# The two-buffer loop helper, extended to run a lagging step, and all five engine streams rewritten on top of it

A Trainium2 kernel in raw Bass, reviewed for correctness before it was run.

## The reference

~~~python
import numpy as np
import jax
import jax.numpy as jnp
def _softmax(x, axis=-1):
    return jax.nn.softmax(x, axis=axis)
def _gelu(x):
    return jax.nn.gelu(x, approximate=True)
def _silu(x):
    return jax.nn.silu(x)
def _sigmoid(x):
    return jax.nn.sigmoid(x)
def _layernorm(x, axis=-1, eps=1e-05):
    m = jnp.mean(x, axis=axis, keepdims=True)
    v = jnp.var(x, axis=axis, keepdims=True)
    return (x - m) / jnp.sqrt(v + eps)
def _scatter_add(tgt, idx, src, axis=0):
    return tgt.at[idx].add(src)
def _segment_sum(src, seg, n):
    return jax.ops.segment_sum(src, seg, n)
kernel_name = 'mk_gnn_preln_d1_gnn_r8_5bf8d1'
def setup_inputs(seed: int=0):
    np.random.seed(seed)
    _w = jnp.asarray
    def _rec_inputs():
        import jax
        import jax.numpy as jnp
        _gk = jax.random.key(seed)
        x = -0.000202 + 1 * jax.random.normal(jax.random.fold_in(_gk, 1), (12500, 128), jnp.float32)
        src = jax.random.randint(jax.random.fold_in(_gk, 2), (400000,), 0, 12500, jnp.int32)
        dst = jnp.minimum((12500 * jax.random.uniform(jax.random.fold_in(_gk, 3), (400000,)) ** 2.0).astype(jnp.int32), 99999)
        _o = jnp.argsort(dst, stable=True)
        src = src[_o]
        dst = dst[_o]
        edge_attr_64 = 0.000155561 + 1.00019 * jax.random.normal(jax.random.fold_in(_gk, 11), (400000, 64), jnp.float32)
        return (x, src, dst, edge_attr_64)
    x, src, dst, edge_attr_64 = _rec_inputs()
    def _L0_gnn_setup():
        import jax, jax.numpy as jnp
        import numpy as np
        N_NODES, N_EDGES = (6250, 75000)
        NODE_DIM, EDGE_DIM = (128, 64)
        H, HD = (4, 32)
        key = jax.random.key(seed)
        k = jax.random.split(key, 6)
        node_features = jax.random.normal(k[0], (N_NODES, NODE_DIM), jnp.float32)
        edge_indices = jax.random.randint(k[1], (2, N_EDGES), 0, N_NODES, jnp.int32)
        edge_features = jax.random.normal(k[2], (N_EDGES, EDGE_DIM), jnp.float32)
        W_node = jax.random.normal(k[3], (H * HD, NODE_DIM), jnp.float32) / np.sqrt(NODE_DIM).astype(np.float32)
        W_edge = jax.random.normal(k[4], (H * HD, EDGE_DIM), jnp.float32) / np.sqrt(EDGE_DIM).astype(np.float32)
        a = jax.random.normal(k[5], (H, 3 * HD), jnp.float32)
        return {'node_features': node_features, 'edge_indices': edge_indices, 'edge_features': edge_features, 'W_node': W_node, 'W_edge': W_edge, 'a': a}
    _L0_gnn_all = _L0_gnn_setup()
    _L0_gnn_in = {k: v for k, v in _L0_gnn_all.items() if k in ('W_node', 'W_edge', 'a')}
    del _L0_gnn_all
    return {'x': x, 'src': src, 'dst': dst, 'edge_attr_64': edge_attr_64, 'L0_gnn_W_node': _L0_gnn_in['W_node'], 'L0_gnn_W_edge': _L0_gnn_in['W_edge'], 'L0_gnn_a': _L0_gnn_in['a']}
def reference(x, src, dst, edge_attr_64, L0_gnn_W_node, L0_gnn_W_edge, L0_gnn_a):
    import jax
    import jax.numpy as jnp
    def _L0_gnn_ref(node_features, edge_indices, edge_features, W_node, W_edge, a):
        import jax, jax.numpy as jnp
        import numpy as np
        N_NODES, N_EDGES = (6250, 75000)
        NODE_DIM, EDGE_DIM = (128, 64)
        H, HD = (4, 32)
        num_nodes = node_features.shape[0]
        num_edges = edge_indices.shape[1]
        h = (node_features @ W_node.T).reshape(num_nodes, H, HD)
        e = (edge_features @ W_edge.T).reshape(num_edges, H, HD)
        src, tgt = (edge_indices[0], edge_indices[1])
        h_src = h[src]
        h_tgt = h[tgt]
        att_in = jnp.concatenate([h_src, h_tgt, e], axis=-1)
        att = jnp.sum(att_in * a, axis=-1)
        att = jnp.where(att > 0, att, 0.2 * att)
        m = jnp.maximum(jax.ops.segment_max(att, tgt, num_segments=num_nodes), 0.0)
        ex = jnp.exp(att - m[tgt])
        ones = jnp.ones((num_edges,), node_features.dtype)
        deg = jax.ops.segment_sum(ones, tgt, num_segments=num_nodes)
        denom = jax.ops.segment_sum(ex, tgt, num_segments=num_nodes) + (num_edges - deg)[:, None] * jnp.exp(-m)
        w = ex / denom[tgt]
        h_prime = jax.ops.segment_sum(w[:, :, None] * h_src, tgt, num_segments=num_nodes)
        return h_prime.reshape(num_nodes, H * HD)
    edge_index = jnp.stack([src, dst])
    h = jnp.maximum(_layernorm(x, axis=-1), 0.0)
    x = x + _L0_gnn_ref(h, edge_index, edge_attr_64, L0_gnn_W_node, L0_gnn_W_edge, L0_gnn_a)
    return x
_drawn_inputs = setup_inputs
def setup_inputs(seed=0):
    import zlib
    import numpy as np
    out = dict(_drawn_inputs(seed))
    spreads = {}
    factors = {}
    for name, (base, spread) in spreads.items():
        noise = np.random.default_rng([zlib.crc32(name.encode()), seed]).standard_normal(out[name].shape)
        drawn = base * np.exp(spread * noise) if base else spread * noise
        out[name] = jnp.asarray(drawn.astype(out[name].dtype))
    for name, factor in factors.items():
        out[name] = (out[name] * factor).astype(out[name].dtype)
    return out
~~~

## The kernel before

This version passed the check below.

Parts that the change does not touch are left out, as marked.

~~~python
from contextlib import ExitStack
import concourse.bass as bass
from concourse import mybir
F32 = mybir.dt.float32
I32 = mybir.dt.int32
ALU = mybir.AluOpType
ACT = mybir.ActivationFunctionType
AX_X = mybir.AxisListType.X
P = 128
CHUNK = 25
SLOTS = CHUNK + 1
GROUP = 7
OUT_GROUP = 14
PROBES = 10
EPS = 1e-5
SLOPE = 0.2
def gnn_kernel(nc, x, src, dst_runs, dst, run_heads, run_edges, feats, w_node, w_node_t, w_edge, a_cols, out):
    E, N, D = dst.shape[0] * dst.shape[1], out.shape[0], out.shape[1]
    H = 4
    HD = D // H
    FE = w_edge.shape[1]
    RUN = E // P
    T = RUN // CHUNK
    PAIRS = SLOTS // 2
    KT = N // P
    HW = HD + 1
    W = H * HW
    RW = W + H
    HEADS, HEAD = run_heads.shape[1], dst.shape[1]
    assert RUN == T * CHUNK and T % 2 == 1 and N == KT * P and KT % (2 * GROUP) == 0
    table = nc.dram_tensor("table", (N, W), F32).ap()
    tgt_table = nc.dram_tensor("tgt_table", (N, H), F32).ap()
    dst_f = nc.dram_tensor("dst_f", (HEADS, HEAD), F32).ap()
    first_edge = nc.dram_tensor("first_edge", (N, 1), I32).ap()
    seeds = nc.dram_tensor("seeds", (E + N, H), F32).ap()
    running = nc.dram_tensor("running", (E + P, RW), F32).ap()
# ... lines 37 to 45 left out
    with ExitStack() as ctx:
        def sb(name, shape, dt=F32):
            return ctx.enter_context(nc.sbuf_tensor(name, shape, dt))
        def sem(name):
            return ctx.enter_context(nc.semaphore(name))
# ... lines 51 to 142 left out
        banks = ctx.enter_context(nc.psum_tensor("banks", [P, 8, 512], F32))
# ... lines 144 to 150 left out
        counted, pieces, piece_ready, probe_in, probed = sem("counted"), sem("pieces"), sem("piece_ready"), pair("probe_in"), sem("probed")
        x_in, x_stats, x_aggr, x_var, x_dev, x_rstd, x_normed = pair("x_in"), sem("x_stats"), sem("x_aggr"), sem("x_var"), sem("x_dev"), sem("x_rstd"), sem("x_normed")
        transposed, ht_ready, projected, tab_ready, table_out, tgt_kept = pair("transposed"), sem("ht_ready"), sem("projected"), sem("tab_ready"), pair("table_out"), sem("tgt_kept")
        tgt_out, node_step, nodes_placed, first_out = sem("tgt_out"), sem("node_step"), sem("nodes_placed"), sem("first_out")
        edge_step, tail_diag, tail_spread, same_ready, tail_ready, tail_end_in, tail_step = (
            sem("edge_step"), sem("tail_diag"), sem("tail_spread"), sem("same_ready"), sem("tail_ready"), sem("tail_end_in"), sem("tail_step"))
        run_seed_in, staged, seed_out, seeds_ready = sem("run_seed_in"), sem("staged"), pair("seed_out"), sem("seeds_ready")
        src_in, dstc_in, seed_in, feat_in, rows_in = pair("src_in"), pair("dstc_in"), pair("seed_in"), pair("feat_in"), pair("rows_in")
        carries, scores_ready, kept, seeded, tgt_filled, added, scored, leaked, floored, topped = (
# ... lines 160 to 169 left out
            sem("last_staged"), pair("fin_in"), pair("xg_in"), sem("fin_step"), sem("fin_exp_in"), sem("fin_exp"), sem("fin_free"),
            sem("y_ready"), pair("y_out"))
        block = ctx.enter_context(nc.Block())
        def at_least(eng, s, value):
            if not (isinstance(value, int) and value <= 0):
                eng.wait_ge(s, value)
        def pairwise(eng, n, step):
            step(0, 0, 0)
            with eng.Fori(0, (n - 1) // 2) as j:
                step(2 * j + 1, 1, j)
                step(2 * j + 2, 0, j + 1)
        NG = KT // GROUP
        NS = (KT + 2) // PROBES
        NO = KT // OUT_GROUP
        assert NG % 2 == 0 and NS % 2 == 0 and NO % 2 == 1 and NS * PROBES == KT + 2
        @block.sync
        def _(sp):
            sp.dma_start(dst_all, dst_v).then_inc(dst_in, 16)
            sp.dma_start(heads_i[:, :], run_heads).then_inc(heads_in, 16)
            sp.dma_start(wn[:, :], w_node).then_inc(weights_in, 16)
            sp.dma_start(wc[:, 0:W].rearrange("p (h w) -> p h w", h=H)[:, :, 0:HD],
                         w_node_t.rearrange("p (h w) -> p h w", h=H)).then_inc(weights_in, 16)
            for half in range(2):
# ... lines 193 to 197 left out
            sp.wait_ge(zeros_set, 1)
            for half in range(2):
                sp.dma_start(seeds_v[:, half * (RUN * H // 2):(half + 1) * (RUN * H // 2)], zeros).then_inc(seeds_zeroed, 16)
            def load_x(g, b, before):
                at_least(sp, transposed[b], before)
                sp.dma_start(xg[:, b, :, :], x_v[:, bass.ds(g * (GROUP * D), GROUP * D)].rearrange("p (k d) -> p k d", k=GROUP)).then_inc(x_in[b], 16)
            def store_rows(g, b):
                sp.wait_ge(tab_ready, g + 1)
                sp.dma_start(table_v[:, bass.ds(g * GROUP, GROUP), :], tab[:, b, :, 0:W]).then_inc(table_out[b], 16)
            load_x(0, 0, 0)
            load_x(1, 1, 0)
            with sp.Fori(0, NG // 2 - 1) as j:
                store_rows(2 * j, 0)
                load_x(2 * j + 2, 0, j + 1)
                store_rows(2 * j + 1, 1)
                load_x(2 * j + 3, 1, j + 1)
            store_rows(NG - 2, 0)
            store_rows(NG - 1, 1)
            sp.wait_ge(tgt_kept, NG)
            sp.dma_start(tgt_table_v, tgt_all[:, :, :].rearrange("p k h -> p (k h)")).then_inc(tgt_out, 16)
            sp.wait_ge(nodes_placed, 1)
            sp.dma_start(first_edge_v, fe_i[:, :]).then_inc(first_out, 16)
            sp.wait_ge(run_seed_in, 16)
            for b in range(2):
                sp.wait_ge(seed_out[b], 16 * GROUP * NG // 2)
            sp.dma_start(seeds_v[:, 0:H], run_seed[:, :]).then_inc(seeds_ready, 16)
            sp.wait_ge(seeds_ready, 16)
            def store_running(t, b):
                sp.wait_ge(dump_ready, t + 1)
                sp.dma_start(running_v[:, bass.ds(t * (CHUNK * RW), CHUNK * RW)],
                             dump[:, b, :, :].rearrange("p c w -> p (c w)")).then_inc(dumped[b], 16)
            def load_chunk(t, b, before):
                at_least(sp, terms_ready, t - 1)
                sp.dma_start(src_c[:, b, :], src[:, bass.ds(t * CHUNK, CHUNK)]).then_inc(src_in[b], 16)
                sp.dma_start(dst_c[:, b, :], dst_runs[:, bass.ds(t * CHUNK, SLOTS)]).then_inc(dstc_in[b], 16)
                sp.dma_start(seed_c[:, b, :, :], seeds_v[:, bass.ds(t * (CHUNK * H), CHUNK * H)].rearrange("p (c h) -> p c h", h=H)).then_inc(seed_in[b], 16)
                sp.dma_start(feat_c[:, b, :, :].rearrange("p i e -> p (i e)"), feats[bass.ds(t * P, P), :]).then_inc(feat_in[b], 16)
            load_chunk(0, 0, 0)
            load_chunk(1, 1, 0)
            with sp.Fori(0, (T - 3) // 2) as j:
                load_chunk(2 * j + 2, 0, j + 1)
                store_running(2 * j, 0)
                load_chunk(2 * j + 3, 1, j + 1)
                store_running(2 * j + 1, 1)
            load_chunk(T - 1, 0, (T - 1) // 2)
            for t in range(T - 3, T):
                store_running(t, t % 2)
            def load_x_again(g, b, before):
                at_least(sp, y_ready, g - 1)
                sp.dma_start(x_g[:, b, :, :], x_v[:, bass.ds(g * (OUT_GROUP * D), OUT_GROUP * D)].rearrange("p (k d) -> p k d", k=OUT_GROUP)).then_inc(xg_in[b], 16)
            def store_y(g, b):
                sp.wait_ge(y_ready, g + 1)
                sp.dma_start(out_v[:, bass.ds(g * (OUT_GROUP * D), OUT_GROUP * D)], y_g[:, b, :, :].rearrange("p k d -> p (k d)")).then_inc(y_out[b], 16)
            sp.wait_ge(terms_ready, T)
            load_x_again(0, 0, 0)
            load_x_again(1, 1, 0)
            with sp.Fori(0, (NO - 3) // 2) as j:
                load_x_again(2 * j + 2, 0, j + 1)
                store_y(2 * j, 0)
                load_x_again(2 * j + 3, 1, j + 1)
                store_y(2 * j + 1, 1)
            load_x_again(NO - 1, 0, (NO - 1) // 2)
            for g in range(NO - 3, NO):
                store_y(g, g % 2)
            sp.wait_ge(y_out[0], 16 * ((NO + 1) // 2))
            sp.wait_ge(y_out[1], 16 * (NO // 2))
        @block.gpsimd
        def _(pool):
            def gather(to, rows_of, idx):
                return pool.indirect_dma_start(to, None, rows_of, bass.IndirectOffsetOnAxis(ap=idx, axis=0))
            def scatter(rows_of, idx, values):
                return pool.indirect_dma_start(rows_of, bass.IndirectOffsetOnAxis(ap=idx, axis=0), values, None)
            pool.iota(node_i[:, :], pattern=[[1, KT + 2]], base=0, channel_multiplier=KT).then_inc(node_iota, 1)
            pool.iota(run_spare_i[:, :], pattern=[[0, 1]], base=E, channel_multiplier=1).then_inc(node_iota, 1)
            pool.memset(ident[:, :], 0.0).then_inc(ident_zero, 1)
            pool.memset(ones[:, :], 1.0).then_inc(ones_set, 1)
            pool.wait_ge(ident_zero, 1)
            pool.affine_select(out=ident[:, :], in_=ident[:, :], compare_op=ALU.not_equal, fill=1.0, base=0,
                               pattern=[[-1, P]], channel_multiplier=1).then_inc(ident_set, 1)
            pool.wait_ge(dst_f_out, 16)
            with pool.Fori(0, NS // 2) as j:
                for b in range(2):
                    pool.wait_ge(piece_ready, 2 * j + b + 1)
                    pool.sem_inc(pool_past, 1)
                    for i in range(PROBES):
                        gather(probe_rows[b][:, i, :], dst_f, piece_i[:, b, i:i + 1]).then_inc(probe_in[b], 16)
            pool.wait_ge(edges_in, 16)
            pool.wait_ge(tgt_out, 16)
            gather(run_seed[:, :], tgt_table, re_i[:, 0:1]).then_inc(run_seed_in, 16)
            pool.wait_ge(seeds_zeroed, 32)
            with pool.Fori(0, NG // 2) as j:
                for b in range(2):
                    pool.wait_ge(staged, 2 * (2 * j + b + 1))
                    pool.sem_inc(pool_past, 1)
                    for i in range(GROUP):
                        scatter(seeds, seed_idx[:, b, i:i + 1], seed_val[:, b, i, :]).then_inc(seed_out[b], 16)
            pool.wait_ge(first_out, 16)
            pool.wait_ge(tail_ready, 1)
            gather(tail_end_i[:, :], first_edge, tail_next_i[:, :]).then_inc(tail_end_in, 16)
            for b in range(2):
                pool.wait_ge(table_out[b], 16 * NG // 2)
            def gather_chunk(t, b, before):
                pool.wait_ge(src_in[b], 16 * (before + 1))
                pool.sem_inc(pool_past, 1)
                for c in range(CHUNK):
                    gather(rows[:, b, c, :], table, src_c[:, b, c:c + 1]).then_inc(rows_in[b], 16)
            pairwise(pool, T, gather_chunk)
            pool.wait_ge(dumped[0], 16 * ((T + 1) // 2))
            pool.wait_ge(dumped[1], 16 * (T // 2))
            pool.wait_ge(tail_step, 3)
            gather(tail_row[:, :], running[0:E, :], tail_last_i[:, :]).then_inc(tail_row_in, 16)
            pool.wait_ge(merged_ready, 1)
            scatter(running, tail_put_i[:, :], merged[:, :]).then_inc(merged_out, 16)
            pool.wait_ge(merged_out, 16)
            def gather_last(g, b, before):
                pool.wait_ge(last_staged, g + 1)
                at_least(pool, y_ready, g - 1)
                pool.sem_inc(pool_past, 1)
                for i in range(OUT_GROUP):
                    gather(fin_rows[:, b, i, :], running[0:E, :], last_idx[:, b, i:i + 1]).then_inc(fin_in[b], 16)
            pairwise(pool, NO, gather_last)
        @block.tensor
        def _(pe):
            pe.wait_ge(weights_in, 16 * 5)
            pe.wait_ge(spread_a, H)
            pe.matmul(banks[:, 7, 0:2 * H], wn[:, :], ab[:, 0:2, :].rearrange("p j h -> p (j h)"), start=True, stop=True).then_inc(vectors, 1)
            pe.matmul(banks[:, 7, 2 * H:3 * H], we2[:, :, :].rearrange("p a f -> p (a f)"), ab[:, 2, :], start=True, stop=True).then_inc(vectors, 1)
            pe.wait_ge(tail_diag, 1)
            pe.wait_ge(ones_set, 1)
            pe.matmul(banks[:, 6, 0:P], ones[:, :], diag[:, 0, :], start=True, stop=True).then_inc(tail_spread, 1)
            pe.wait_ge(ident_set, 1)
            pe.wait_ge(weights_ready, 3)
            pe.wait_ge(same_ready, 1)
            with pe.Fori(0, NG // 2) as j:
                for b in range(2):
                    g = 2 * j + b
                    pe.wait_ge(x_normed, g + 1)
                    pe.wait_ge(ht_ready, 2 * g)
                    for i in range(GROUP):
                        at = banks[:, 2 * b + i // 4, (i % 4) * P:(i % 4 + 1) * P]
                        last = pe.transpose(at, xg[:, b, i, :], ident[:, :])
                    last.then_inc(transposed[b], 1)
                    pe.wait_ge(ht_ready, 2 * g + 2)
                    pe.wait_ge(tab_ready, g)
                    for i in range(GROUP):
                        last = pe.matmul(banks[:, 4 + i // 2, (i % 2) * RW:(i % 2 + 1) * RW], ht[:, i * P:(i + 1) * P], wc[:, :],
                                         start=True, stop=True)
                    last.then_inc(projected, 1)
            pe.wait_ge(tab_ready, NG)
            def score_chunk(t, b, before):
                pe.wait_ge(feat_in[b], 16 * (before + 1))
                for i in range(PAIRS):
                    last = pe.matmul(banks[:, b, i * 2 * H:(i + 1) * 2 * H], feat_c[:, b, i, :],
                                     wscore[:, :, :].rearrange("p a h -> p (a h)"), start=True, stop=True)
                last.then_inc(scores_ready, 1)
            pairwise(pe, T, score_chunk)
            pe.wait_ge(gmax_diag, 1)
            pe.matmul(banks[:, 2, :], ones[:, :], diag[:, :, :].rearrange("p h q -> p (h q)"), start=True, stop=True).then_inc(gmax_spread, 1)
            pe.wait_ge(tail_scaled, 1)
            pe.matmul(banks[:, 3, 0:W], same[:, :], tail_s[:, :, :].rearrange("p h w -> p (h w)"), start=True, stop=True).then_inc(tail_sums, 1)
        @block.scalar
        def _(act):
            act.wait_ge(dst_in, 16)
            act.activation(dst_all_f, dst_all, ACT.Copy).then_inc(dst_float, 1)
            def deviation(g):
                act.wait_ge(x_var, g + 1)
                act.activation(dev[:, :], var[:, :], ACT.Sqrt).then_inc(x_dev, 1)
            def relu(g, b, before):
                act.wait_ge(transposed[b], before + 1)
                at_least(act, projected, g)
                flat = banks[:, 2 * b:2 * b + 2, :].rearrange("p a n -> p (a n)")
                act.activation(ht[:, 0:4 * P], flat[:, 0:4 * P], ACT.Relu).then_inc(ht_ready, 1)
                act.activation(ht[:, 4 * P:GROUP * P], flat[:, 4 * P:GROUP * P], ACT.Relu).then_inc(ht_ready, 1)
            deviation(0)
            with act.Fori(0, NG // 2 - 1) as j:
                relu(2 * j, 0, j)
                deviation(2 * j + 1)
                relu(2 * j + 1, 1, j)
                deviation(2 * j + 2)
            relu(NG - 2, 0, NG // 2 - 1)
            deviation(NG - 1)
            relu(NG - 1, 1, NG // 2 - 1)
            act.wait_ge(nodes_placed, 3)
            act.wait_ge(tgt_kept, NG)
            with act.Fori(0, NG // 2) as j:
                for b in range(2):
                    g = 2 * j + b
                    act.wait_ge(seed_out[b], 16 * GROUP * j)
                    act.activation(seed_idx[:, b, :], seed_at[:, bass.ds(g * GROUP, GROUP)], ACT.Copy).then_inc(staged, 1)
                    act.activation(seed_val[:, b, :, :], tgt_all[:, bass.ds(g * GROUP, GROUP), :], ACT.Copy).then_inc(staged, 1)
            def exps(t, b):
                act.wait_ge(expo_ready, t + 1)
                act.activation(expd[:, :, :, :], expo[:, :, :, :], ACT.Exp).then_inc(exps_ready, 1)
            def widen(t, b):
                act.wait_ge(fade_ready, t + 1)
                at_least(act, summed, t - 1)
                act.activation(fade_w[:, b, :, :, :], fade[:, b, :, None, :].to_broadcast([P, H, HW, SLOTS]), ACT.Copy).then_inc(fade_wide, 1)
            def carry(t, b):
                act.wait_ge(summed, t)
                act.activation(terms[:, :, :, 0], sums[:, 1 - b, :, :, CHUNK], ACT.Copy).then_inc(carried, 1)
            def empty(t, b, before):
                act.wait_ge(summed, t + 1)
                at_least(act, dumped[b], 16 * before)
                act.activation(dump[:, b, :, 0:W].rearrange("p c (h w) -> p h w c", h=H), sums[:, b, :, :, 1:SLOTS], ACT.Copy)
                act.activation(dump[:, b, :, W:RW].rearrange("p c h -> p h c"), top[:, b, :, 1:SLOTS], ACT.Copy).then_inc(dump_ready, 1)
            exps(0, 0)
            widen(0, 0)
            with act.Fori(0, (T - 1) // 2) as j:
                exps(2 * j + 1, 1)
                widen(2 * j + 1, 1)
                carry(2 * j + 1, 1)
                empty(2 * j, 0, j)
                exps(2 * j + 2, 0)
                widen(2 * j + 2, 0)
                carry(2 * j + 2, 0)
                empty(2 * j + 1, 1, j)
            empty(T - 1, 0, (T - 1) // 2)
            act.wait_ge(tail_max, 1)
            act.activation(ge[:, :, :], gd[:, :, :], ACT.Exp).then_inc(tail_scale, 1)
            def stage_last(g, b, before):
                at_least(act, fin_in[b], 16 * OUT_GROUP * before)
                act.activation(last_idx[:, b, :], last_at[:, bass.ds(g * OUT_GROUP, OUT_GROUP)], ACT.Copy).then_inc(last_staged, 1)
            def fin_exps(g):
                act.wait_ge(fin_exp_in, g + 1)
                act.activation(d1[:, :, :], fin_top[:, :, :], ACT.Exp, scale=-1.0).then_inc(fin_exp, 1)
            stage_last(0, 0, 0)
            stage_last(1, 1, 0)
            with act.Fori(0, (NO - 3) // 2) as j:
                fin_exps(2 * j)
                stage_last(2 * j + 2, 0, j + 1)
                fin_exps(2 * j + 1)
                stage_last(2 * j + 3, 1, j + 1)
            fin_exps(NO - 3)
            stage_last(NO - 1, 0, (NO - 1) // 2)
            fin_exps(NO - 2)
            fin_exps(NO - 1)
        @block.vector
        def _(dve):
            dve.wait_ge(heads_in, 16)
            dve.tensor_copy(heads_f[:, :], heads_i[:, :]).then_inc(ids_ready, 1)
            dve.wait_ge(node_iota, 2)
            dve.tensor_copy(run_spare[:, :], run_spare_i[:, :])
            dve.tensor_copy(node_id[:, :], node_i[:, :]).then_inc(ids_ready, 1)
            dve.memset(ab[:, :, :], 0.0).then_inc(cleared, 1)
            dve.memset(wscore[:, :, :], 0.0).then_inc(cleared, 1)
            dve.memset(zeros, 0.0).then_inc(zeros_set, 1)
            dve.wait_ge(ids_ready, 2)
            def find_piece(s, b):
                at_least(dve, located, s - 1)
                for i in range(PROBES):
                    at_least(dve, counted, s * PROBES + i)
                    dve.tensor_scalar(junk[:, :], heads_f[:, :], node_id[:, bass.ds(s * PROBES + i, 1)], None, ALU.is_lt, ALU.add,
                                      accum_out=piece[:, b, i:i + 1]).then_inc(counted, 1)
                dve.wait_ge(counted, (s + 1) * PROBES)
                dve.tensor_scalar(piece[:, b, :], piece[:, b, :], -1.0, 0.0, ALU.add, ALU.max).then_inc(pieces, 1)
                dve.wait_ge(pieces, s + 1)
                dve.tensor_copy(piece_i[:, b, :], piece[:, b, :]).then_inc(piece_ready, 1)
            def count_piece(s, b, before):
                dve.wait_ge(probe_in[b], 16 * PROBES * (before + 1))
                for i in range(PROBES):
                    at_least(dve, probed, s * PROBES + i)
                    dve.tensor_scalar(junk2[:, :], probe_rows[b][:, i, :], node_id[:, bass.ds(s * PROBES + i, 1)], None, ALU.is_lt,
                                      ALU.add, accum_out=below[:, b, i:i + 1]).then_inc(probed, 1)
                dve.wait_ge(probed, (s + 1) * PROBES)
                dve.scalar_tensor_tensor(fe[:, bass.ds(s * PROBES, PROBES)], piece[:, b, :], float(HEAD), below[:, b, :], ALU.mult, ALU.add).then_inc(located, 1)
            find_piece(0, 0)
            find_piece(1, 1)
            with dve.Fori(0, NS // 2 - 1) as j:
                count_piece(2 * j, 0, j)
                find_piece(2 * j + 2, 0)
                count_piece(2 * j + 1, 1, j)
                find_piece(2 * j + 3, 1)
            count_piece(NS - 2, 0, NS // 2 - 1)
            count_piece(NS - 1, 1, NS // 2 - 1)
            dve.wait_ge(cleared, 2)
            dve.wait_ge(weights_in, 16 * 5)
            for h in range(H):
                dve.tensor_copy(ab[HD * h:HD * (h + 1), :, h], ac[HD * h:HD * (h + 1), :]).then_inc(spread_a, 1)
            dve.wait_ge(vectors, 2)
            dve.tensor_copy(wc[:, 0:W].rearrange("p (h w) -> p h w", h=H)[:, :, HD], banks[:, 7, 0:H])
            dve.tensor_copy(wc[:, W:RW], banks[:, 7, H:2 * H]).then_inc(weights_ready, 1)
            for half in range(2):
                dve.tensor_copy(wscore[FE * half:FE * (half + 1), half, :], banks[FE * half:FE * (half + 1), 7, 2 * H:3 * H]).then_inc(weights_ready, 1)
            step = 0
            def link(s, ins):
                nonlocal step
                step += 1
                ins.then_inc(s, 1)
                dve.wait_ge(s, step)
            dve.wait_ge(edges_in, 16)
            link(edge_step, dve.tensor_copy(re[:, :], re_i[:, :]))
            link(edge_step, dve.tensor_tensor(cont[:, :], re[:, 1:2], re[:, 2:3], ALU.is_equal))
            link(edge_step, dve.scalar_tensor_tensor(tail_id[:, :], re[:, 1:2], 1.0, cont[:, :], ALU.add, ALU.mult))
            link(edge_step, dve.tensor_scalar(tail_id[:, :], tail_id[:, :], -1.0, None, ALU.add))
            link(edge_step, dve.tensor_tensor(bt[:, 0:1], re[:, 3:4], re[:, 1:2], ALU.is_equal))
            link(edge_step, dve.tensor_tensor(bt[:, 1:2], re[:, 3:4], re[:, 4:5], ALU.is_equal))
            link(edge_step, dve.tensor_tensor(bt[:, 2:3], bt[:, 0:1], bt[:, 1:2], ALU.mult))
            link(edge_step, dve.tensor_scalar(bt[:, 3:4], bt[:, 2:3], -1.0, 1.0, ALU.mult, ALU.add))
            link(edge_step, dve.tensor_tensor(rep[:, :], bt[:, 3:4], cont[:, :], ALU.mult))
            dve.tensor_scalar(tail_next_i[:, :], re[:, 1:2], 1.0, None, ALU.add).then_inc(tail_ready, 1)
            dve.wait_ge(ident_set, 1)
            dve.tensor_scalar(diag[:, 0, :], ident[:, :], tail_id[:, 0:1], None, ALU.mult).then_inc(tail_diag, 1)
            dve.wait_ge(tail_spread, 1)
            dve.tensor_scalar(same[:, :], banks[:, 6, 0:P], tail_id[:, 0:1], None, ALU.is_equal).then_inc(same_ready, 1)
            def normalize(g, b, before):
                dve.wait_ge(x_in[b], 16 * (before + 1))
                for i in range(GROUP):
                    last = dve.bn_stats(st[:, i, :], xg[:, b, i, :])
                last.then_inc(x_stats, 1)
                dve.wait_ge(x_stats, g + 1)
                dve.sem_inc(dve_past, 1)
                for i in range(GROUP):
                    last = dve.bn_aggr(mv[:, i, :], st[:, i, :])
                last.then_inc(x_aggr, 1)
                dve.wait_ge(x_aggr, g + 1)
                dve.tensor_scalar(var[:, :], mv[:, :, 1], EPS, None, ALU.add).then_inc(x_var, 1)
                dve.wait_ge(x_dev, g + 1)
                dve.reciprocal(rstd[:, :], dev[:, :]).then_inc(x_rstd, 1)
                dve.wait_ge(x_rstd, g + 1)
                for i in range(GROUP):
                    last = dve.tensor_scalar(xg[:, b, i, :], xg[:, b, i, :], mv[:, i, 0:1], rstd[:, i:i + 1], ALU.subtract, ALU.mult)
                last.then_inc(x_normed, 1)
            def take_rows(g, b, before):
                dve.wait_ge(projected, g + 1)
                at_least(dve, table_out[b], 16 * before)
                dve.tensor_copy(tab[:, b, 0:GROUP - 1, :].rearrange("p (a i) w -> p a (i w)", i=2), banks[:, 4:7, 0:2 * RW])
                dve.tensor_copy(tab[:, b, GROUP - 1, :], banks[:, 7, 0:RW]).then_inc(tab_ready, 1)
                dve.wait_ge(tab_ready, g + 1)
                dve.tensor_copy(tgt_all[:, bass.ds(g * GROUP, GROUP), :], tab[:, b, :, W:RW]).then_inc(tgt_kept, 1)
            normalize(0, 0, 0)
            with dve.Fori(0, NG // 2 - 1) as j:
                normalize(2 * j + 1, 1, j)
                take_rows(2 * j, 0, j)
                normalize(2 * j + 2, 0, j + 1)
                take_rows(2 * j + 1, 1, j)
            normalize(NG - 1, 1, NG // 2 - 1)
            take_rows(NG - 2, 0, NG // 2 - 1)
            take_rows(NG - 1, 1, NG // 2 - 1)
            step = 0
            link(node_step, dve.tensor_tensor(deg[:, :], fe[:, 1:KT + 1], fe[:, 0:KT], ALU.subtract))
            link(node_step, dve.tensor_scalar(some[:, :], deg[:, :], 0.0, None, ALU.is_gt))
            link(node_step, dve.tensor_scalar(none_n[:, :], deg[:, :], -1.0, float(E), ALU.mult, ALU.add))
            link(node_step, dve.tensor_scalar(spare[:, :], node_id[:, 0:KT], float(E), None, ALU.add))
            link(node_step, dve.tensor_tensor(seed_at[:, :], fe[:, 0:KT], spare[:, :], ALU.subtract))
            link(node_step, dve.tensor_tensor(seed_at[:, :], seed_at[:, :], some[:, :], ALU.mult))
            dve.tensor_copy(fe_i[:, :], fe[:, 0:KT]).then_inc(nodes_placed, 1)
            dve.tensor_tensor(seed_at[:, :], seed_at[:, :], spare[:, :], ALU.add).then_inc(nodes_placed, 1)
            dve.tensor_scalar(last_at[:, :], fe[:, 1:KT + 1], -1.0, 0.0, ALU.add, ALU.max).then_inc(nodes_placed, 1)
            dve.wait_ge(tail_end_in, 16)
            step = 0
            dve.tensor_scalar(tail_last_i[:, :], tail_end_i[:, :], -1.0, None, ALU.add)
            link(tail_step, dve.tensor_scalar(tail_end[:, :], tail_end_i[:, :], -1.0, None, ALU.add))
            link(tail_step, dve.scalar_tensor_tensor(tail_put[:, :], tail_end[:, :], run_spare[:, 0:1], rep[:, :], ALU.subtract, ALU.mult))
            link(tail_step, dve.tensor_tensor(tail_put_i[:, :], tail_put[:, :], run_spare[:, :], ALU.add))
# ... lines 552 to 562 left out
            def flat4(ap):
                return ap.rearrange("p h w s -> p (h w s)")
            def chunk(t, b, before):
                at_least(dve, summed, t)
                dve.wait_ge(dstc_in[b], 16 * (before + 1))
                dve.tensor_tensor(keep[:, :, 1:SLOTS], dst_c[:, b, None, 1:SLOTS].to_broadcast([P, H, CHUNK]),
                                  dst_c[:, b, None, 0:CHUNK].to_broadcast([P, H, CHUNK]), ALU.is_equal).then_inc(kept, 1)
                dve.wait_ge(seed_in[b], 16 * (before + 1))
                dve.tensor_copy(seed_s[:, :, 0], tgt_s[:, :, CHUNK])
                dve.tensor_copy(seed_s[:, :, 1:SLOTS], seed_c[:, b, :, :].rearrange("p c h -> p h c")).then_inc(seeded, 1)
# ... lines 573 to 576 left out
                dve.wait_ge(scores_ready, t + 1)
                dve.tensor_tensor(att[:, :, :], banks[:, b, 0:CHUNK * H].rearrange("p (c h) -> p h c", h=H), tgt_s[:, :, 1:SLOTS], ALU.add).then_inc(added, 1)
                dve.wait_ge(added, t + 1)
                dve.wait_ge(rows_in[b], 16 * CHUNK * (before + 1))
                rows_h = rows[:, b, :, :].rearrange("p c (h w) -> p h w c", h=H)
                dve.tensor_tensor(att[:, :, :], att[:, :, :], rows_h[:, :, HD, :], ALU.add).then_inc(scored, 1)
# ... lines 583 to 585 left out
                dve.tensor_copy(att_s[:, :, 0], top[:, 1 - b, :, CHUNK])
                dve.tensor_scalar(att_s[:, :, 1:SLOTS], att[:, :, :], 0.0, None, ALU.max).then_inc(floored, 1)
                dve.wait_ge(floored, t + 1)
                at_least(dve, dump_ready, t - 1)
# ... lines 590 to 599 left out
                dve.wait_ge(fade_ready, t + 1)
                dve.tensor_tensor(terms[:, :, :, 1:SLOTS], rows_h, expd[:, 1, :, None, :].to_broadcast([P, H, HW, CHUNK]), ALU.mult).then_inc(terms_ready, 1)
                dve.wait_ge(terms_ready, t + 1)
                dve.wait_ge(fade_wide, t + 1)
# ... lines 604 to 607 left out
            dve.wait_ge(topped, T)
            dve.tensor_tensor(diag[:, :, :], ident[:, None, :].to_broadcast([P, H, P]), top[:, 0, :, CHUNK:SLOTS].to_broadcast([P, H, P]), ALU.mult).then_inc(gmax_diag, 1)
            dve.wait_ge(gmax_spread, 1)
            step = 3
# ... lines 612 to 615 left out
            dve.tensor_tensor(gd[:, 0, :], top[:, 0, :, CHUNK], merged[:, W:RW], ALU.subtract)
            dve.tensor_tensor(gd[:, 1, :], tail_row[:, W:RW], merged[:, W:RW], ALU.subtract).then_inc(tail_max, 1)
            dve.wait_ge(tail_scale, 1)
            dve.wait_ge(summed, T)
            dve.tensor_tensor(tail_s[:, :, :], sums[:, 0, :, :, CHUNK], ge[:, 0, :, None].to_broadcast([P, H, HW]), ALU.mult).then_inc(tail_scaled, 1)
            row_h = tail_row[:, 0:W].rearrange("p (h w) -> p h w", h=H)
            link(tail_step, dve.tensor_tensor(row_h, row_h, ge[:, 1, :, None].to_broadcast([P, H, HW]), ALU.mult))
            dve.wait_ge(tail_sums, 1)
            dve.tensor_tensor(merged[:, 0:W], banks[:, 3, 0:W], tail_row[:, 0:W], ALU.add).then_inc(merged_ready, 1)
            def finish(g, b, before):
                dve.wait_ge(fin_in[b], 16 * OUT_GROUP * (before + 1))
                fin_h = fin_rows[:, b, :, 0:W].rearrange("p k (h w) -> p k h w", h=H)
                at = bass.ds(g * OUT_GROUP, OUT_GROUP)
                dve.tensor_copy(fin_top[:, :, :], fin_rows[:, b, :, W:RW]).then_inc(fin_exp_in, 1)
                dve.wait_ge(fin_exp, g + 1)
                dve.tensor_tensor(d2[:, :, :], d1[:, :, :], none_n[:, at, None].to_broadcast([P, OUT_GROUP, H]), ALU.mult).then_inc(fin_step, 1)
                dve.wait_ge(fin_step, 4 * g + 1)
                dve.tensor_tensor(d2[:, :, :], d2[:, :, :], fin_h[:, :, :, HD], ALU.add).then_inc(fin_step, 1)
                dve.wait_ge(fin_step, 4 * g + 2)
                dve.reciprocal(d2[:, :, :], d2[:, :, :]).then_inc(fin_step, 1)
                dve.wait_ge(fin_step, 4 * g + 3)
                dve.tensor_tensor(d2[:, :, :], d2[:, :, :], some[:, at, None].to_broadcast([P, OUT_GROUP, H]), ALU.mult).then_inc(fin_step, 1)
                dve.wait_ge(fin_step, 4 * g + 4)
                at_least(dve, y_out[b], 16 * before)
                y_h = y_g[:, b, :, :].rearrange("p k (h w) -> p k h w", h=H)
                dve.tensor_tensor(y_h, fin_h[:, :, :, 0:HD], d2[:, :, :, None].to_broadcast([P, OUT_GROUP, H, HD]), ALU.mult).then_inc(fin_free, 1)
                dve.wait_ge(fin_free, g + 1)
                dve.wait_ge(xg_in[b], 16 * (before + 1))
                dve.tensor_tensor(y_g[:, b, :, :], y_g[:, b, :, :], x_g[:, b, :, :], ALU.add).then_inc(y_ready, 1)
            pairwise(dve, NO, finish)
def kernel(**inputs):
# ... lines 647 to 685 left out
    args = {n: nc.dram_tensor(f"in_{n}", v.shape, mybir.dt.from_np(v.dtype), kind="ExternalInput").ap() for n, v in arrays.items()}
    out = nc.dram_tensor("out", (padded, d), F32, kind="ExternalOutput").ap()
# ... lines 688 to 691 left out
~~~

## The change

The kernel had many hand-peeled two-buffer loops, each with its own prologue, `Fori` body and epilogue. The change folds them into one helper, `pairwise`, which peels two or three trips, loops over the rest with fixed buffer parity, and can run a second step one or two trips behind the first. Every engine then states only its step and its lagging step. Work, buffers and semaphores are meant to stay as they were, with at most a small reordering inside a stream.

~~~diff
--- before.py
+++ after.py
@@ -172,13 +172,25 @@
         block = ctx.enter_context(nc.Block())
         def at_least(eng, s, value):
             if not (isinstance(value, int) and value <= 0):
                 eng.wait_ge(s, value)
-        def pairwise(eng, n, step):
-            step(0, 0, 0)
-            with eng.Fori(0, (n - 1) // 2) as j:
-                step(2 * j + 1, 1, j)
-                step(2 * j + 2, 0, j + 1)
+        def pairwise(eng, n, step, lagging=None, lag=1):
+            def both(t, b, before):
+                step(t, b, before)
+                if lagging and not (isinstance(t, int) and t < lag):
+                    if lag == 1:
+                        lagging(t - 1, 1 - b, before if b else before - 1)
+                    else:
+                        lagging(t - 2, b, before - 1)
+            peeled = 2 + n % 2
+            for t in range(peeled):
+                both(t, t % 2, t // 2)
+            with eng.Fori(0, (n - peeled) // 2) as j:
+                for i in range(2):
+                    both(peeled + 2 * j + i, (peeled + i) % 2, (peeled + i) // 2 + j)
+            if lagging:
+                for t in range(n - lag, n):
+                    lagging(t, t % 2, t // 2)
         NG = KT // GROUP
         NS = (KT + 2) // PROBES
         NO = KT // OUT_GROUP
         assert NG % 2 == 0 and NS % 2 == 0 and NO % 2 == 1 and NS * PROBES == KT + 2
@@ -200,20 +212,12 @@
                 sp.dma_start(seeds_v[:, half * (RUN * H // 2):(half + 1) * (RUN * H // 2)], zeros).then_inc(seeds_zeroed, 16)
             def load_x(g, b, before):
                 at_least(sp, transposed[b], before)
                 sp.dma_start(xg[:, b, :, :], x_v[:, bass.ds(g * (GROUP * D), GROUP * D)].rearrange("p (k d) -> p k d", k=GROUP)).then_inc(x_in[b], 16)
-            def store_rows(g, b):
+            def store_rows(g, b, before):
                 sp.wait_ge(tab_ready, g + 1)
                 sp.dma_start(table_v[:, bass.ds(g * GROUP, GROUP), :], tab[:, b, :, 0:W]).then_inc(table_out[b], 16)
-            load_x(0, 0, 0)
-            load_x(1, 1, 0)
-            with sp.Fori(0, NG // 2 - 1) as j:
-                store_rows(2 * j, 0)
-                load_x(2 * j + 2, 0, j + 1)
-                store_rows(2 * j + 1, 1)
-                load_x(2 * j + 3, 1, j + 1)
-            store_rows(NG - 2, 0)
-            store_rows(NG - 1, 1)
+            pairwise(sp, NG, load_x, store_rows, lag=2)
             sp.wait_ge(tgt_kept, NG)
             sp.dma_start(tgt_table_v, tgt_all[:, :, :].rearrange("p k h -> p (k h)")).then_inc(tgt_out, 16)
             sp.wait_ge(nodes_placed, 1)
             sp.dma_start(first_edge_v, fe_i[:, :]).then_inc(first_out, 16)
@@ -221,9 +225,9 @@
             for b in range(2):
                 sp.wait_ge(seed_out[b], 16 * GROUP * NG // 2)
             sp.dma_start(seeds_v[:, 0:H], run_seed[:, :]).then_inc(seeds_ready, 16)
             sp.wait_ge(seeds_ready, 16)
-            def store_running(t, b):
+            def store_running(t, b, before):
                 sp.wait_ge(dump_ready, t + 1)
                 sp.dma_start(running_v[:, bass.ds(t * (CHUNK * RW), CHUNK * RW)],
                              dump[:, b, :, :].rearrange("p c w -> p (c w)")).then_inc(dumped[b], 16)
             def load_chunk(t, b, before):
@@ -231,35 +235,17 @@
                 sp.dma_start(src_c[:, b, :], src[:, bass.ds(t * CHUNK, CHUNK)]).then_inc(src_in[b], 16)
                 sp.dma_start(dst_c[:, b, :], dst_runs[:, bass.ds(t * CHUNK, SLOTS)]).then_inc(dstc_in[b], 16)
                 sp.dma_start(seed_c[:, b, :, :], seeds_v[:, bass.ds(t * (CHUNK * H), CHUNK * H)].rearrange("p (c h) -> p c h", h=H)).then_inc(seed_in[b], 16)
                 sp.dma_start(feat_c[:, b, :, :].rearrange("p i e -> p (i e)"), feats[bass.ds(t * P, P), :]).then_inc(feat_in[b], 16)
-            load_chunk(0, 0, 0)
-            load_chunk(1, 1, 0)
-            with sp.Fori(0, (T - 3) // 2) as j:
-                load_chunk(2 * j + 2, 0, j + 1)
-                store_running(2 * j, 0)
-                load_chunk(2 * j + 3, 1, j + 1)
-                store_running(2 * j + 1, 1)
-            load_chunk(T - 1, 0, (T - 1) // 2)
-            for t in range(T - 3, T):
-                store_running(t, t % 2)
+            pairwise(sp, T, load_chunk, store_running, lag=2)
             def load_x_again(g, b, before):
                 at_least(sp, y_ready, g - 1)
                 sp.dma_start(x_g[:, b, :, :], x_v[:, bass.ds(g * (OUT_GROUP * D), OUT_GROUP * D)].rearrange("p (k d) -> p k d", k=OUT_GROUP)).then_inc(xg_in[b], 16)
-            def store_y(g, b):
+            def store_y(g, b, before):
                 sp.wait_ge(y_ready, g + 1)
                 sp.dma_start(out_v[:, bass.ds(g * (OUT_GROUP * D), OUT_GROUP * D)], y_g[:, b, :, :].rearrange("p k d -> p (k d)")).then_inc(y_out[b], 16)
             sp.wait_ge(terms_ready, T)
-            load_x_again(0, 0, 0)
-            load_x_again(1, 1, 0)
-            with sp.Fori(0, (NO - 3) // 2) as j:
-                load_x_again(2 * j + 2, 0, j + 1)
-                store_y(2 * j, 0)
-                load_x_again(2 * j + 3, 1, j + 1)
-                store_y(2 * j + 1, 1)
-            load_x_again(NO - 1, 0, (NO - 1) // 2)
-            for g in range(NO - 3, NO):
-                store_y(g, g % 2)
+            pairwise(sp, NO, load_x_again, store_y, lag=2)
             sp.wait_ge(y_out[0], 16 * ((NO + 1) // 2))
             sp.wait_ge(y_out[1], 16 * (NO // 2))
         @block.gpsimd
         def _(pool):
@@ -274,24 +260,24 @@
             pool.wait_ge(ident_zero, 1)
             pool.affine_select(out=ident[:, :], in_=ident[:, :], compare_op=ALU.not_equal, fill=1.0, base=0,
                                pattern=[[-1, P]], channel_multiplier=1).then_inc(ident_set, 1)
             pool.wait_ge(dst_f_out, 16)
-            with pool.Fori(0, NS // 2) as j:
-                for b in range(2):
-                    pool.wait_ge(piece_ready, 2 * j + b + 1)
-                    pool.sem_inc(pool_past, 1)
-                    for i in range(PROBES):
-                        gather(probe_rows[b][:, i, :], dst_f, piece_i[:, b, i:i + 1]).then_inc(probe_in[b], 16)
+            def probe(s, b, before):
+                pool.wait_ge(piece_ready, s + 1)
+                pool.sem_inc(pool_past, 1)
+                for i in range(PROBES):
+                    gather(probe_rows[b][:, i, :], dst_f, piece_i[:, b, i:i + 1]).then_inc(probe_in[b], 16)
+            pairwise(pool, NS, probe)
             pool.wait_ge(edges_in, 16)
             pool.wait_ge(tgt_out, 16)
             gather(run_seed[:, :], tgt_table, re_i[:, 0:1]).then_inc(run_seed_in, 16)
             pool.wait_ge(seeds_zeroed, 32)
-            with pool.Fori(0, NG // 2) as j:
-                for b in range(2):
-                    pool.wait_ge(staged, 2 * (2 * j + b + 1))
-                    pool.sem_inc(pool_past, 1)
-                    for i in range(GROUP):
-                        scatter(seeds, seed_idx[:, b, i:i + 1], seed_val[:, b, i, :]).then_inc(seed_out[b], 16)
+            def scatter_seeds(g, b, before):
+                pool.wait_ge(staged, 2 * g + 2)
+                pool.sem_inc(pool_past, 1)
+                for i in range(GROUP):
+                    scatter(seeds, seed_idx[:, b, i:i + 1], seed_val[:, b, i, :]).then_inc(seed_out[b], 16)
+            pairwise(pool, NG, scatter_seeds)
             pool.wait_ge(first_out, 16)
             pool.wait_ge(tail_ready, 1)
             gather(tail_end_i[:, :], first_edge, tail_next_i[:, :]).then_inc(tail_end_in, 16)
             for b in range(2):
@@ -327,23 +313,21 @@
             pe.matmul(banks[:, 6, 0:P], ones[:, :], diag[:, 0, :], start=True, stop=True).then_inc(tail_spread, 1)
             pe.wait_ge(ident_set, 1)
             pe.wait_ge(weights_ready, 3)
             pe.wait_ge(same_ready, 1)
-            with pe.Fori(0, NG // 2) as j:
-                for b in range(2):
-                    g = 2 * j + b
-                    pe.wait_ge(x_normed, g + 1)
-                    pe.wait_ge(ht_ready, 2 * g)
-                    for i in range(GROUP):
-                        at = banks[:, 2 * b + i // 4, (i % 4) * P:(i % 4 + 1) * P]
-                        last = pe.transpose(at, xg[:, b, i, :], ident[:, :])
-                    last.then_inc(transposed[b], 1)
-                    pe.wait_ge(ht_ready, 2 * g + 2)
-                    pe.wait_ge(tab_ready, g)
-                    for i in range(GROUP):
-                        last = pe.matmul(banks[:, 4 + i // 2, (i % 2) * RW:(i % 2 + 1) * RW], ht[:, i * P:(i + 1) * P], wc[:, :],
-                                         start=True, stop=True)
-                    last.then_inc(projected, 1)
+            def project(g, b, before):
+                pe.wait_ge(x_normed, g + 1)
+                at_least(pe, ht_ready, 2 * g)
+                for i in range(GROUP):
+                    last = pe.transpose(banks[:, 2 * b + i // 4, (i % 4) * P:(i % 4 + 1) * P], xg[:, b, i, :], ident[:, :])
+                last.then_inc(transposed[b], 1)
+                pe.wait_ge(ht_ready, 2 * g + 2)
+                at_least(pe, tab_ready, g)
+                for i in range(GROUP):
+                    last = pe.matmul(banks[:, 4 + i // 2, (i % 2) * RW:(i % 2 + 1) * RW], ht[:, i * P:(i + 1) * P], wc[:, :],
+                                     start=True, stop=True)
+                last.then_inc(projected, 1)
+            pairwise(pe, NG, project)
             pe.wait_ge(tab_ready, NG)
             def score_chunk(t, b, before):
                 pe.wait_ge(feat_in[b], 16 * (before + 1))
                 for i in range(PAIRS):
@@ -358,34 +342,25 @@
         @block.scalar
         def _(act):
             act.wait_ge(dst_in, 16)
             act.activation(dst_all_f, dst_all, ACT.Copy).then_inc(dst_float, 1)
-            def deviation(g):
+            def deviation(g, b, before):
                 act.wait_ge(x_var, g + 1)
                 act.activation(dev[:, :], var[:, :], ACT.Sqrt).then_inc(x_dev, 1)
             def relu(g, b, before):
                 act.wait_ge(transposed[b], before + 1)
                 at_least(act, projected, g)
                 flat = banks[:, 2 * b:2 * b + 2, :].rearrange("p a n -> p (a n)")
                 act.activation(ht[:, 0:4 * P], flat[:, 0:4 * P], ACT.Relu).then_inc(ht_ready, 1)
                 act.activation(ht[:, 4 * P:GROUP * P], flat[:, 4 * P:GROUP * P], ACT.Relu).then_inc(ht_ready, 1)
-            deviation(0)
-            with act.Fori(0, NG // 2 - 1) as j:
-                relu(2 * j, 0, j)
-                deviation(2 * j + 1)
-                relu(2 * j + 1, 1, j)
-                deviation(2 * j + 2)
-            relu(NG - 2, 0, NG // 2 - 1)
-            deviation(NG - 1)
-            relu(NG - 1, 1, NG // 2 - 1)
+            pairwise(act, NG, deviation, relu)
             act.wait_ge(nodes_placed, 3)
             act.wait_ge(tgt_kept, NG)
-            with act.Fori(0, NG // 2) as j:
-                for b in range(2):
-                    g = 2 * j + b
-                    act.wait_ge(seed_out[b], 16 * GROUP * j)
-                    act.activation(seed_idx[:, b, :], seed_at[:, bass.ds(g * GROUP, GROUP)], ACT.Copy).then_inc(staged, 1)
-                    act.activation(seed_val[:, b, :, :], tgt_all[:, bass.ds(g * GROUP, GROUP), :], ACT.Copy).then_inc(staged, 1)
+            def stage_seeds(g, b, before):
+                at_least(act, seed_out[b], 16 * GROUP * before)
+                act.activation(seed_idx[:, b, :], seed_at[:, bass.ds(g * GROUP, GROUP)], ACT.Copy).then_inc(staged, 1)
+                act.activation(seed_val[:, b, :, :], tgt_all[:, bass.ds(g * GROUP, GROUP), :], ACT.Copy).then_inc(staged, 1)
+            pairwise(act, NG, stage_seeds)
             def exps(t, b):
                 act.wait_ge(expo_ready, t + 1)
                 act.activation(expd[:, :, :, :], expo[:, :, :, :], ACT.Exp).then_inc(exps_ready, 1)
             def widen(t, b):
@@ -399,39 +374,23 @@
                 act.wait_ge(summed, t + 1)
                 at_least(act, dumped[b], 16 * before)
                 act.activation(dump[:, b, :, 0:W].rearrange("p c (h w) -> p h w c", h=H), sums[:, b, :, :, 1:SLOTS], ACT.Copy)
                 act.activation(dump[:, b, :, W:RW].rearrange("p c h -> p h c"), top[:, b, :, 1:SLOTS], ACT.Copy).then_inc(dump_ready, 1)
-            exps(0, 0)
-            widen(0, 0)
-            with act.Fori(0, (T - 1) // 2) as j:
-                exps(2 * j + 1, 1)
-                widen(2 * j + 1, 1)
-                carry(2 * j + 1, 1)
-                empty(2 * j, 0, j)
-                exps(2 * j + 2, 0)
-                widen(2 * j + 2, 0)
-                carry(2 * j + 2, 0)
-                empty(2 * j + 1, 1, j)
-            empty(T - 1, 0, (T - 1) // 2)
+            def weights(t, b, before):
+                exps(t, b)
+                widen(t, b)
+                if not (isinstance(t, int) and t == 0):
+                    carry(t, b)
+            pairwise(act, T, weights, empty)
             act.wait_ge(tail_max, 1)
             act.activation(ge[:, :, :], gd[:, :, :], ACT.Exp).then_inc(tail_scale, 1)
             def stage_last(g, b, before):
                 at_least(act, fin_in[b], 16 * OUT_GROUP * before)
                 act.activation(last_idx[:, b, :], last_at[:, bass.ds(g * OUT_GROUP, OUT_GROUP)], ACT.Copy).then_inc(last_staged, 1)
-            def fin_exps(g):
+            def fin_exps(g, b, before):
                 act.wait_ge(fin_exp_in, g + 1)
                 act.activation(d1[:, :, :], fin_top[:, :, :], ACT.Exp, scale=-1.0).then_inc(fin_exp, 1)
-            stage_last(0, 0, 0)
-            stage_last(1, 1, 0)
-            with act.Fori(0, (NO - 3) // 2) as j:
-                fin_exps(2 * j)
-                stage_last(2 * j + 2, 0, j + 1)
-                fin_exps(2 * j + 1)
-                stage_last(2 * j + 3, 1, j + 1)
-            fin_exps(NO - 3)
-            stage_last(NO - 1, 0, (NO - 1) // 2)
-            fin_exps(NO - 2)
-            fin_exps(NO - 1)
+            pairwise(act, NO, stage_last, fin_exps)
         @block.vector
         def _(dve):
             dve.wait_ge(heads_in, 16)
             dve.tensor_copy(heads_f[:, :], heads_i[:, :]).then_inc(ids_ready, 1)
@@ -441,9 +400,9 @@
             dve.memset(ab[:, :, :], 0.0).then_inc(cleared, 1)
             dve.memset(wscore[:, :, :], 0.0).then_inc(cleared, 1)
             dve.memset(zeros, 0.0).then_inc(zeros_set, 1)
             dve.wait_ge(ids_ready, 2)
-            def find_piece(s, b):
+            def find_piece(s, b, before):
                 at_least(dve, located, s - 1)
                 for i in range(PROBES):
                     at_least(dve, counted, s * PROBES + i)
                     dve.tensor_scalar(junk[:, :], heads_f[:, :], node_id[:, bass.ds(s * PROBES + i, 1)], None, ALU.is_lt, ALU.add,
@@ -459,17 +418,9 @@
                     dve.tensor_scalar(junk2[:, :], probe_rows[b][:, i, :], node_id[:, bass.ds(s * PROBES + i, 1)], None, ALU.is_lt,
                                       ALU.add, accum_out=below[:, b, i:i + 1]).then_inc(probed, 1)
                 dve.wait_ge(probed, (s + 1) * PROBES)
                 dve.scalar_tensor_tensor(fe[:, bass.ds(s * PROBES, PROBES)], piece[:, b, :], float(HEAD), below[:, b, :], ALU.mult, ALU.add).then_inc(located, 1)
-            find_piece(0, 0)
-            find_piece(1, 1)
-            with dve.Fori(0, NS // 2 - 1) as j:
-                count_piece(2 * j, 0, j)
-                find_piece(2 * j + 2, 0)
-                count_piece(2 * j + 1, 1, j)
-                find_piece(2 * j + 3, 1)
-            count_piece(NS - 2, 0, NS // 2 - 1)
-            count_piece(NS - 1, 1, NS // 2 - 1)
+            pairwise(dve, NS, find_piece, count_piece)
             dve.wait_ge(cleared, 2)
             dve.wait_ge(weights_in, 16 * 5)
             for h in range(H):
                 dve.tensor_copy(ab[HD * h:HD * (h + 1), :, h], ac[HD * h:HD * (h + 1), :]).then_inc(spread_a, 1)
@@ -523,17 +474,9 @@
                 dve.tensor_copy(tab[:, b, 0:GROUP - 1, :].rearrange("p (a i) w -> p a (i w)", i=2), banks[:, 4:7, 0:2 * RW])
                 dve.tensor_copy(tab[:, b, GROUP - 1, :], banks[:, 7, 0:RW]).then_inc(tab_ready, 1)
                 dve.wait_ge(tab_ready, g + 1)
                 dve.tensor_copy(tgt_all[:, bass.ds(g * GROUP, GROUP), :], tab[:, b, :, W:RW]).then_inc(tgt_kept, 1)
-            normalize(0, 0, 0)
-            with dve.Fori(0, NG // 2 - 1) as j:
-                normalize(2 * j + 1, 1, j)
-                take_rows(2 * j, 0, j)
-                normalize(2 * j + 2, 0, j + 1)
-                take_rows(2 * j + 1, 1, j)
-            normalize(NG - 1, 1, NG // 2 - 1)
-            take_rows(NG - 2, 0, NG // 2 - 1)
-            take_rows(NG - 1, 1, NG // 2 - 1)
+            pairwise(dve, NG, normalize, take_rows)
             step = 0
             link(node_step, dve.tensor_tensor(deg[:, :], fe[:, 1:KT + 1], fe[:, 0:KT], ALU.subtract))
             link(node_step, dve.tensor_scalar(some[:, :], deg[:, :], 0.0, None, ALU.is_gt))
             link(node_step, dve.tensor_scalar(none_n[:, :], deg[:, :], -1.0, float(E), ALU.mult, ALU.add))
~~~

## The check

The check is the build for the chip, then a run in the instruction-level simulator with its race detector on. The run must end, and the outputs must be finite and agree with the reference within bounds. The ways it can end:

A. it passes
B. a data race: two accesses to the same memory (SBUF, PSUM or DRAM) that nothing orders, a PSUM bank conflict among them
C. a semaphore race: a wait that different increments can meet, or an increment or clear that is not ordered with a wait and can change what the wait sees
D. deadlock or hang: instructions wait on each other for ever, whether the build finds the cycle, the simulator stops, or the run times out
E. NaN or inf turns up in an output or on the way
F. wrong values: finite, but they differ from the reference by more than the check allows
G. a read of memory that was never written or still holds another tile's data, or an access out of bounds
H. the build refuses the kernel: no space, an operand or instruction that the hardware rules do not allow, or a check of the builder such as low-precision accumulation
I. the chip stops the program with an error

## The review, before the run

**Sizes.** 12500 nodes padded to 128·14 give KT = 98, so NG = 14, NS = 10 and NO = 7. RUN = 3125 gives T = 125.

**Helper arithmetic.** `peeled = 2 + n % 2` is 2 for NG and NS, and 3 for NO and T. The loops run 6, 4, 2 and 61 trips. The last looped index is 13, 9, 6 and 124, so each step runs exactly n times.
- Parity `(peeled + i) % 2` and `before = (peeled + i) // 2 + j` equal t % 2 and t // 2.
- With lag 1, `before if b else before - 1` is (t-1)//2. With lag 2, `before - 1` is (t-2)//2.
- The epilogue `range(n - lag, n)` supplies the remaining trips.
- Every function passed in now takes three arguments.

**Streams whose order is unchanged.**
- `find_piece`/`count_piece` still run f0 f1 c0 f2 c1 … f9 c8 c9, so `located >= s - 1` is always met by an earlier count.
- `normalize`/`take_rows` keep their sequence.
- `weights`/`empty` keep theirs, with `carry` skipped only at t = 0.
- `stage_last`/`fin_exps` run s0 s1 f0 s2 f1 … s6 f5 f6, as before.
- `load_chunk`/`store_running` and `load_x_again`/`store_y` are also identical.

**Reordered on sync.** `load_x(g)` now precedes `store_rows(g-2)`.
- Reuse of `xg[b]` is held by `at_least(sp, transposed[b], before)`. That follows PE's reads and, through `x_normed`, the vector engine's in-place writes.
- The dropped `tab_ready` wait is not needed for `xg`. The Trainium skill's TensorE page says matmuls finish in program order, so the increment on the last transpose covers all seven.
- `tab[b]` reuse is still held by `table_out[b]` in `take_rows`.
- Successive increments of `x_in[b]` are separated by the consumer's wait, which precedes `transposed[b]`.

**Reordered on scalar.** This place deserves the least trust: `deviation(g+1)` now runs before `relu(g)`, where it used to follow it.
- `var` is a single buffer. The vector engine rewrites it for g+1 only after `dve.wait_ge(x_dev, g + 1)` in trip g, so `deviation(g)` has read it.
- `dev` is a single buffer. `deviation(g+1)` waits `x_var >= g+2`. That increment follows the vector engine's `x_rstd >= g+1` wait, so the reciprocal has read the old value.
- `ht` is still held by `projected >= g`.

**Deadlock across the two reorderings.** `deviation(g+1)` needs the first half of `normalize(g+1)`. That needs `load_x(g+1)`, hence the transposes of g-1, hence `relu(g-2)`. On the vector queue it also needs `take_rows(g-1)`, hence the matmuls of g-1, hence `relu(g-1)`. Both relus precede it on scalar, and nothing in the chain needs `relu(g)`.
On sync, `load_x(g+1)` sits behind `store_rows(g-2)`, which needs `take_rows(g-2)`; that take comes before `normalize(g)`. One consistent order starts: L0 L1, norm 0, norm 1, T0, R0, M0, L2, take 0, store 0, norm 2, T1, R1, M1, L3. The pattern then repeats.

**PSUM.** Transposes use banks 0–3 by parity and projections use banks 4–7. `project` keeps `ht_ready >= 2g` before the transposes and `tab_ready >= g` before the matmuls. Skipping both at g = 0 is right. Earlier readers of banks 6 and 7 are covered by `weights_ready` and `same_ready`.

**Newly static trips.** `staged` rises by 2 per group against `2 * g + 2`. `seed_out[b]` reaches 7·7·16 = 784, which equals `16 * GROUP * NG // 2`. `gather_last(1)` and `widen(1)` skip waits whose value is zero, which were trivially true before.

**Remaining doubts.** `peeled + 2 * j` puts an integer on the left of a loop expression, which the visible old code never did with addition; the multiplied form `2 * j` was already used. Parts of `chunk` are not shown and now receive integers 1 and 2. The visible lines go through `at_least` or plain arithmetic and handle these. The numerics are untouched.

Chances: A 90, B 3, C 2, D 2, E 0.5, F 0.5, G 0.5, H 1, I 0.5.
Forecast: A

## The result

The version passed the check.

## Why

The helper gives each step the same trips, parities and counts as the hand-written loops. With KT = 98 and T = 125, `peeled = 2 + n % 2` is 2 for NG = 14 and NS = 10, and 3 for NO = 7 and T = 125. The `Fori` loops then run 6, 4, 2 and 61 times and end on the last index. Since `(n - peeled)` is even, no trip is left over, and since each pass of the loop advances t by two, `(peeled + i) % 2` is the true parity on every looped trip.

Only two streams change order.

**Scalar.** The old order was deviation 0, relu 0, deviation 1, relu 1. `pairwise(act, NG, deviation, relu)` gives deviation 0, deviation 1, relu 0, deviation 2, relu 1.
- `deviation(g + 1)` waits on `x_var`, which `normalize(g + 1)` raises.
- On the vector engine `take_rows(g - 1)` stands before `normalize(g + 1)` and waits for the matmuls of g - 1.
- Those matmuls wait `pe.wait_ge(ht_ready, 2 * g + 2)` in their own trip, which needs `relu(g - 1)`.
- `relu(g - 1)` stands before `deviation(g + 1)` on scalar, so the chain ends.

One trip more of lag would close a cycle (not run). With `lag=2`, scalar would hold deviation 2 ahead of relu 0. On the vector engine `take_rows(0)` stands ahead of `normalize(2)`. Deviation 2 would wait for `normalize(2)`, stuck behind `take_rows(0)`, which waits for matmuls that wait for relu 0, stuck behind deviation 2.

The single buffers `var` and `dev` also hold.
- `normalize(g)` waits `x_dev >= g + 1` before the next trip rewrites `var`.
- `normalize(g)` also waits `x_rstd >= g + 1` before the next trip raises `x_var`, so `deviation(g + 1)` cannot overwrite `dev` under the reciprocal.

**Sync.** `load_x(g)` now precedes `store_rows(g - 2)`, where it used to follow it.
- `xg[b]` is guarded by `at_least(sp, transposed[b], before)`, raised on the last of seven transposes.
- `tab[b]` is guarded separately, by `at_least(dve, table_out[b], 16 * before)` in `take_rows`.

The old `tab_ready` wait ahead of the load came after the matmuls of g - 2, and so after the transposes of g - 2, so for `xg[b]` it repeated what `transposed[b]` already gives. With it gone, `transposed[b]` has to hold on its own: had that wait been dropped, or passed a `before` one too small, the DMA could have written `xg[b]` before PE had read the old group (not run).

**PSUM and `ht`.** With deviation moved forward, `x_normed` for the next group can arrive before relu of the current one. PE still passes its own wait for relu g before the transposes of g + 1, so banks 0–3 are not rewritten under scalar's reads. `ht` is held by `at_least(act, projected, g)`.

**Lagging counts.** `before if b else before - 1` is (t - 1)//2 for lag 1, and `before - 1` is (t - 2)//2 for lag 2. Always using `before` at lag 1 would make `empty(t - 1)` ask for one store of `dump[1]` too many: `empty(1)` would wait for `dumped[1] >= 16`, which only the store of chunk 1, after `empty(1)`, can bring (not run).

**Not settled.** One passing run does not show whether the two new orders change the time. Sizes other than these, such as a loop of zero trips, were not run. Some lines of `chunk` are left out; the pass covers them, but their waits cannot be traced here.

## On a chip

No chip run is shown. The code orders every reuse traced here by a semaphore, so different engine timing should not undo it; the single increment on the last of seven transposes or matmuls rests on the Trainium skill's TensorE page, which says matmuls start and complete in program order.

## The review in hindsight

The review was right, and the step that decided it was the search for a cycle through the moved `deviation(g+1)`. It followed the need from scalar to the vector queue, on to PE, and back to scalar, and found that "Both relus precede it on scalar, and nothing in the chain needs `relu(g)`." Comparing old and new order stream by stream had first reduced the question to two places.

It also separated `xg` from `tab` on sync, and so showed that the wait which no longer comes before the load had not been needed for that buffer. The build settled its doubt about an integer on the left of a loop expression.

One thing could have been sharper. The review lists `ht_ready >= 2g` before the transposes among the PSUM waits without saying that it is redundant. PE's wait for `2 * g + 2` in the previous trip already implies that value, so the first wait adds nothing after trip 0. This does not alter the forecast.

## What to carry to other kernels

When hand-peeled loops are folded into a helper, write out the old and new order of each engine's stream and spend the effort where they differ. For each moved step, follow what it waits for through the other engines' queues, and check that the chain comes back to its own engine only at earlier steps. Then name, for each buffer, the wait or waits that still guard its reuse after the change, since a wait that disappears from in front of an access may have been what guarded it, even if it was written for another buffer. Check a lagging step's count for both parities, with numbers.
